# A change to a kernel

A Trainium2 kernel in raw Bass. Each change is traced through the code before it is run; then its result is given, and at the end why.

## The inputs

From the reference program:

~~~python
kernel_name = 'mk_xattn_ffn_d4_seqx_r8_1e4b64'
~~~

The reference program's inputs, by name, type and shape:

~~~text
x: float32 [4, 256, 256]
ctx_1024: float32 [4, 256, 128]
L0_xattn_Wq: float32 [256, 2048]
L0_xattn_Wk: float32 [128, 2048]
L0_xattn_Wv: float32 [128, 2048]
L0_xattn_Wo: float32 [2048, 256]
L0_xattn_gq: float32 [128]
L0_xattn_gk: float32 [128]
L0_ffn_w_gate: float32 [1024, 256]
L0_ffn_w_up: float32 [1024, 256]
L0_ffn_w_down: float32 [256, 1024]
L1_xattn_Wq: float32 [128, 128]
L1_xattn_bq: float32 [128]
L1_xattn_Wk: float32 [128, 128]
L1_xattn_bk: float32 [128]
L1_ffn_w_gate: float32 [1024, 256]
L1_ffn_w_up: float32 [1024, 256]
L1_ffn_w_down: float32 [256, 1024]
L2_xattn_Wq: float32 [256, 256]
L2_xattn_bq: float32 [256]
L2_xattn_Wk: float32 [128, 256]
L2_xattn_bk: float32 [256]
L2_xattn_Wv: float32 [128, 256]
L2_xattn_bv: float32 [256]
L2_xattn_Wkv_dca: float32 [128, 512]
L2_xattn_bkv_dca: float32 [512]
L2_xattn_qn_w: float32 [16]
L2_xattn_qn_b: float32 [16]
L2_xattn_kn_w: float32 [16]
L2_xattn_kn_b: float32 [16]
L2_xattn_kn_dca_w: float32 [16]
L2_xattn_kn_dca_b: float32 [16]
L2_xattn_Wo: float32 [256, 256]
L2_xattn_bo: float32 [256]
L2_ffn_lut: float32 [16]
L2_ffn_gate_idx: int32 [688, 256]
L2_ffn_up_idx: int32 [688, 256]
L2_ffn_down_idx: int32 [256, 688]
L3_xattn_in_proj_w: float32 [256, 128]
L3_xattn_conv_w: float32 [256, 1, 4]
L3_xattn_conv_b: float32 [256]
L3_xattn_x_proj_w: float32 [40, 256]
L3_xattn_dt_proj_w: float32 [256, 8]
L3_xattn_dt_proj_b: float32 [256]
L3_xattn_A_log: float32 [256, 16]
L3_xattn_D: float32 [256]
L3_ffn_SU_ug: float32 [256]
L3_ffn_SU_dp: float32 [1024]
L3_ffn_Wscale_ug: float32 [2048]
L3_ffn_Wscale_dp: float32 [256]
L3_ffn_W_up: float32 [1024, 256]
L3_ffn_W_gate: float32 [1024, 256]
L3_ffn_W_down: float32 [256, 1024]
~~~

## The kernel

This version passes the check below. Parts that the changes do not touch are left out, as marked.

~~~python
from contextlib import ExitStack
import concourse.bass as bass
from concourse import mybir
F32 = mybir.dt.float32
BF16 = mybir.dt.bfloat16
FP8 = mybir.dt.float8e4
I32 = mybir.dt.int32
U32 = mybir.dt.uint32
ALU = mybir.AluOpType
ACT = mybir.ActivationFunctionType
AX = mybir.AxisListType
P = 128
B, S, DIM, CDIM = 4, 256, 256, 128
T = B * S
NT = T // P
TPH = NT // 2
HALF = T // 2
KD = DIM // P
H0, D0 = 16, 128
FF = 1024
FC = FF // P
# ... lines 22 to 26 left out
STK = 6 * HD2
HPB = 4
VW = 2 * (HD2 + 1)
NST, DTR, TAPS = 16, 8, 4
LN_EPS, RMS_EPS, QK_EPS = 1e-5, 1e-5, 1e-6
EXPO = 0x7F800000
TINY = 2.0 ** -100
BLK = 32
# ... lines 35 to 42 left out
def build(nc, a, out, stop=99):
    with ExitStack() as ctx:
        def sb(name, shape, dt=F32):
            return ctx.enter_context(nc.sbuf_tensor(name, shape, dt))
        def sem(name):
            return ctx.enter_context(nc.semaphore(name))
        PS = ctx.enter_context(nc.psum_tensor("PS", [P, 8, 512], F32))
        def bank(i):
            return PS[:, i, :]
        PRJ = PS[:, 0:2, :].rearrange("p a n -> p (a n)")
        S_BANK, PT_BANK, O_BANK, W_BANK, SSM_BANK = 2, 4, 5, 6, 7
        X = sb("X", [P, NT, DIM])
        xn = sb("xn", [P, TPH, DIM])
# ... lines 56 to 62 left out
        identb = sb("identb", [P, P], BF16)
        ones = sb("ones", [P, P])
        ctxT = sb("ctxT", [P, T])
        regA = sb("regA", [P, 14336])
# ... lines 67 to 99 left out
        QP = 3 * FF * KD // (H0 // 2 - 2)
# ... lines 101 to 137 left out
        raw0 = regC[:, 0:3 * FF * KD]
        mx_am = sb("mx_am", [P, QP // BLK])
        mx_s = sb("mx_s", [P, QP // BLK])
        mx_i = sb("mx_i", [P, QP // BLK])
        wn0 = raw0.bitcast(BF16).rearrange("p (s two n) -> p s two n", two=2, n=QP)[:, :, 0, :]
        wgT0, wuT0, wdT0 = tD(KD, FF, dt=BF16), tD(KD, FF, dt=BF16), tD(FC, DIM, dt=BF16)
        tA = carve(regA)
        xv = tA(TPH, DIM)
        x8 = tA(TPH, DIM, dt=FP8)
        xq = [tA(TPH, DIM, dt=BF16) for _ in range(2)]
        xqT = [tA(KD, HALF, dt=BF16) for _ in range(2)]
        sg0 = [tA(512) for _ in range(2)]
        h0 = [tA(FF) for _ in range(2)]
# ... lines 151 to 159 stand in the diff
        AT = tA(2, B, S)
        bq1, bk1 = sb("bq1", [P, 1]), sb("bk1", [P, 1])
        nb1, ls1 = sb("nb1", [P, B, 2]), sb("ls1", [P, B, 2])
        tB = carve(regB)
        wf_g, wf_u, wf_d = tB(KD, FF), tB(KD, FF), tB(FC, DIM)
        hT = tB(FC, HALF)
        sgf = [tB(HALF) for _ in range(2)]
# ... lines 167 to 173 left out
        V2flat = tA(NT * H2 * VW + P)
        V2 = V2flat[:, 0:NT * H2 * VW].rearrange("p (t h w) -> p t h w", t=NT, h=H2)
        pT2 = [tA(2, S) for _ in range(3)]
        tB = carve(regB)
        qf = tB(NT, H2, HD2)
        qs = tB(NT, H2, HD2)
# ... lines 180 to 204 left out
        LP = (2 * NG + ND) // LUT_PIECES
        spare = [xnT[:, :, :].rearrange("p k t -> p (k t)")[:, i * LP:(i + 1) * LP] for i in range(3)]
        spare += [tC(LP) for _ in range(3)] + [tB(LP), ctxT[:, 0:LP]]
        lut_m, lut_b0, lut_alt, lutC, lutD = [v.bitcast(I32) for v in spare[0:3]], spare[3], spare[4:6], spare[6], spare[7]
# ... lines 209 to 213 left out
        bf = [tA(FC, DIM) for _ in range(2)]
# ... lines 215 to 217 left out
        xhT = tA(KD, HALF)
        su_ug, su_dp, ws3 = sb("su_ug", [P, KD]), sb("su_dp", [P, FC]), sb("ws3", [P, 2 * FC])
        ld_x, ld_ctx, ld_c, ld_s = sem("ld_x"), sem("ld_ctx"), sem("ld_c"), sem("ld_s")
        w0_ld, wo_ld = [sem("w0_ld0"), sem("w0_ld1")], [sem("wo_ld0"), sem("wo_ld1")]
        const_set, identb_set, sel_set = sem("const_set"), sem("identb_set"), sem("sel_set")
        dvc, plc, acc_ = sem("dve_chain"), sem("pool_chain"), sem("act_chain")
        ln_mv, ln_rstd, ln_xn, xn_free, ln_T, xnT_done = (
            sem(n) for n in ("ln_mv", "ln_rstd", "ln_xn", "xn_free", "ln_T", "xnT_done"))
        kv_mm, q_mm, kT_tr, ss_mm = sem("kv_mm"), sem("q_mm"), sem("kT_tr"), sem("ss_mm")
        v_evac, kraw_done, q_evac, kT_evac = sem("v_evac"), sem("kraw_done"), sem("q_evac"), sem("kT_evac")
        ksq_done, kss_done, rk_done, kn_done = sem("ksq_done"), sem("kss_done"), sem("rk_done"), sem("kn_done")
        qsq_done, qss_done, rq_done = sem("qsq_done"), sem("qss_done"), sem("rq_done")
        s_mm, nb_done, exp_done, rl_done = sem("s_mm"), sem("nb_done"), sem("exp_done"), sem("rl_done")
        t_mm, pt_evac, o_mm, o_evac, w_mm, w_add = (
            sem(n) for n in ("t_mm", "pt_evac", "o_mm", "o_evac", "w_mm", "w_add"))
        ssm_mm, ssm_use, dA_done, scan_done, prod_done, y_done = (
            sem(n) for n in ("ssm_mm", "ssm_use", "dA_done", "scan_done", "prod_done", "y_done"))
        in_mm, in_evac, conv_done, u_done, xp_mm, xp_used, dtl_done, dt_mm, dt_used, sp_e, sp_z, sp_w_done, dt_done, bc_done, du_done, An_done = (
            sem(n) for n in ("in_mm", "in_evac", "conv_done", "u_done", "xp_mm", "xp_used", "dtl_done", "dt_mm",
                             "dt_used", "sp_e", "sp_z", "sp_w_done", "dt_done", "bc_done", "du_done", "An_done"))
        ld_raw, ld_1, ld_f1, ld_2, ld_i2, ld_3, ld_f3 = (
# ... lines 239 to 246 stand in the diff
        guf_mm, siluf, gated, df_mm, df_add = (sem(n) for n in ("guf_mm", "siluf", "gated", "df_mm", "df_add"))
        kv2_mm, kv2_out, v2_done, ctr2, sq2, var2, dev2 = (sem(n) for n in ("kv2_mm", "kv2_out", "v2_done", "ctr2", "sq2", "var2", "dev2"))
        stk_f, stk_h, stk_r, stk_m, stk_done, stk_tr, stk_out, shift_set, v2_set = (
            sem(n) for n in ("stk_f", "stk_h", "stk_r", "stk_m", "stk_done", "stk_tr", "stk_out", "shift_set", "v2_set"))
        q2_mm, q2_out, s2_mm, max2, mxs_done, mx_tr, mxT_done, st_mm, exp2, o2_mm, o2_norm, co_tr, coT_done, wo2_mm, wo2_add = (
            sem(n) for n in ("q2_mm", "q2_out", "s2_mm", "max2", "mxs_done", "mx_tr", "mxT_done", "st_mm", "exp2", "o2_mm",
                             "o2_norm", "co_tr", "coT_done", "wo2_mm", "wo2_add"))
        lut_bits, lut_leaf, lut_pick, sx_done, z_done, z_tr, z_add, bf_done, hw_mm, wd3_done, hs3_done, xh_mm, xh_out = (
            sem(n) for n in ("lut_bits", "lut_leaf", "lut_pick", "sx_done", "z_done", "z_tr", "z_add", "bf_done", "hw_mm", "wd3_done",
                             "hs3_done", "xh_mm", "xh_out"))
        stored = sem("stored")
        TRANSPOSED = [0, 1, 4, 5, 6, 7, 8, 9, 10, 11, 14, 15]
        def xn_read(n):
            if n in TRANSPOSED:
                return xnT_done, TRANSPOSED.index(n) + 1
            return (q8_done, QX[n - 2] + 1) if n in (2, 3) else (sx_done, n - 11)
        FCH = [FC, C2, FC]
# ... lines 264 to 273 left out
        def _(sp):
            sp.dma_start(ctxT[:, :], a["ctxT"]).then_inc(ld_ctx, 16)
            sp.dma_start(inwT[:], a["inwT"]).then_inc(ld_ctx, 16)
            sp.dma_start(X[:, :, :], a["x"].rearrange("(t p) d -> p t d", p=P)).then_inc(ld_x, 16)
# ... lines 278 to 305 left out
            sp.dma_start(bq1[:, :], a["bq1"]).then_inc(ld_1, 16)
            sp.dma_start(bk1[:, :], a["bk1"]).then_inc(ld_1, 16)
            sp.dma_start(ln2[:, :, :], a["ln2"].rearrange("(o n) d -> o n d", o=1).to_broadcast([P, 6, HD2])).then_inc(ld_2, 16)
            sp.dma_start(mask[:, :], a["mask"]).then_inc(ld_2, 16)
            sp.dma_start(lut[:, :], a["lut"].to_broadcast([P, LUT])).then_inc(ld_i2, 16)
            for tile, name in ((su_ug, "su_ug"), (su_dp, "su_dp"), (ws3, "ws3")):
                sp.dma_start(tile[:, :], a[name]).then_inc(ld_3, 16)
            sp.wait_ge(kT_tr, H0)
            sp.wait_ge(ss_mm, H0)
            sp.dma_start(wq1, a["wq1"]).then_inc(ld_1, 16)
            sp.dma_start(wk1, a["wk1"]).then_inc(ld_1, 16)
            sp.wait_ge(wt_out, 6)
# ... lines 318 to 322 left out
            for tile, name, n in ((bkv2[:, 0:DIM], "bk2", DIM), (bkv2[:, DIM:], "bv2", DIM), (bdca2, "bdca2", 2 * DIM),
                                  (bq2, "bq2", DIM), (bo2, "bo2", DIM)):
                sp.dma_start(tile, a[name].to_broadcast([P, n])).then_inc(ld_2, 16)
            sp.dma_start(shift0, a["shift"]).then_inc(ld_2, 16)
            sp.wait_ge(d0_mm, NT)
# ... lines 328 to 337 left out
            sp.dma_start(wsd, a["wsd"].to_broadcast([P, DIM])).then_inc(ld_f3, 16)
# ... lines 339 to 341 left out
            for t in range(NT):
                sp.dma_start(out.rearrange("(t p) d -> p t d", p=P)[:, t, :], X[:, t, :]).then_inc(stored, 16)
            sp.wait_ge(stored, 16 * NT)
        @block.gpsimd
        def _(pool):
            chain = [0]
            def link(ins, base=0):
                chain[0] += 1
                ins.then_inc(plc, 1)
                pool.wait_ge(plc, base + chain[0])
# ... lines 352 to 373 left out
            def query_scale(h, par):
                pool.wait_ge(qss_done, h + 1)
                pool.tensor_tensor(rq[par][:, :], qss[:, :], neghalf[:, 0:NT], ALU.pow).then_inc(rq_done, 1)
# ... lines 377 to 395 left out
            with pool.Fori(1, H0 // 2 - 1) as hp:
                for par in range(2):
                    project_k(hp * 2 + (par + 1))
                    project_q(hp * 2 + (par + 1), 1 - par)
                    scan_sum(hp * 2 + (par - 2))
            project_k(H0 - 1)
            scan_sum(H0 - 4)
# ... lines 403 to 427 stand in the diff
                    pool.wait_ge(x1_mm, NT)
                    pool.memset(V2flat, 0.0).then_inc(v2_set, 1)
                    pool.wait_ge(v2_set, 1)
                    pool.memset(V2.rearrange("p (b two) h w -> p b two h w", two=2)[:, :, 0, :, HD2:HD2 + 1], 1.0).then_inc(v2_set, 1)
                if n == 7:
                    pool.wait_ge(ld_2, 16 * 13)
                    pool.wait_ge(kv2_out, 12)
                    pool.tensor_tensor(shiftw, shift0[:, 0:H2].unsqueeze(2).to_broadcast([STK, H2, S]),
                                       shift0[:, H2:].unsqueeze(1).to_broadcast([STK, H2, S]), ALU.mult).then_inc(shift_set, 1)
# ... lines 437 to 439 left out
            for st in range(3):
                step = 1 << st
                src = bf[st % 2].rearrange("p (g two s) n -> p g two s n", two=2, s=step)
                dst = bf[(st + 1) % 2].rearrange("p (g two s) n -> p g two s n", two=2, s=step)
                for g in range(FC // (2 * step)):
                    pool.tensor_tensor(dst[:, g, 0, :, :], src[:, g, 0, :, :], src[:, g, 1, :, :], ALU.add).then_inc(bf_done, 1)
                    pool.tensor_tensor(dst[:, g, 1, :, :], src[:, g, 0, :, :], src[:, g, 1, :, :], ALU.subtract).then_inc(bf_done, 1)
                pool.wait_ge(bf_done, sum(FC // (1 << k) for k in range(st + 1)))
# ... lines 448 to 452 left out
        def _(act):
            def ln_out(n):
                act.wait_ge(ln_T, TRANSPOSED.index(n) + 1)
                for k in range(KD):
                    last = act.copy(xnT[:, k, (n % 2) * HALF:(n % 2 + 1) * HALF], bank(k))
                last.then_inc(xnT_done, 1)
            act.wait_ge(const_set, 3)
            for c in range(2):
                for b2 in range(2):
                    act.wait_ge(in_mm, 2 * c + b2 + 1)
                    act.copy(xpad[:, c, 2 * b2:2 * b2 + 2, TAPS - 1:], bank(4 + 2 * c + b2).rearrange("p (b l) -> p b l", b=2)).then_inc(in_evac, 1)
# ... lines 464 to 466 left out
            act.copy(sel[:, :, :], sel0.unsqueeze(2).to_broadcast([96, 2 * NST, P])).then_inc(sel_set, 1)
            for c in range(2):
                act.wait_ge(conv_done, c + 1)
                act.activation(u3[:, c, :, :], prod[:, c, :, :], ACT.Silu, bias=convb[:, c:c + 1]).then_inc(u_done, 1)
            def scan_prepare(s):
                if s == 0:
                    for i in range(2):
                        act.wait_ge(xp_mm, i + 1)
                        act.copy(dtl[:, i * 512:(i + 1) * 512], bank(SSM_BANK)[0:DTR, :]).then_inc(dtl_done, 1)
                elif s <= 2:
                    c = s - 1
                    for i in range(2):
                        act.wait_ge(dt_mm, 2 * c + i + 1)
                        act.activation(dt3[:, c, 2 * i:2 * i + 2, :], bank(SSM_BANK).rearrange("p (b l) -> p b l", b=2),
                                       ACT.Identity, bias=dtb[:, c:c + 1]).then_inc(dt_used, 1)
                elif s == 3:
# ... lines 483 to 485 left out
                    act.activation(sp_y[:, :, :, :], sp_y[:, :, :, :], ACT.Exp, scale=-1.0).then_inc(sp_e, 1)
                    act.activation(A3[:, :, :], A3[:, :, :], ACT.Exp).then_inc(sp_e, 1)
                    act.wait_ge(bc_done, 2)
                    for i, name in enumerate(("wg0", "wu0", "wd0")):
                        act.dma_start(raw0[:, i * FF * KD:(i + 1) * FF * KD], a[name]).then_inc(ld_raw, 16)
                elif s == 4:
                    act.wait_ge(sp_z, 1)
                    act.activation(sp_w[:, :, :, :], sp_y[:, :, :, :], ACT.Square, scale=0.5).then_inc(sp_w_done, 1)
# ... lines 494 to 500 left out
            def query_out(h, par):
                act.wait_ge(q_mm, h + 1)
                act.copy(qT[par][:, :], PRJ).then_inc(q_evac, 1)
            def key_out(h, par):
                act.wait_ge(kT_tr, h + 1)
                act.activation(kT[par][:, :], PRJ, ACT.Copy, scale=gqk[:, 0:1]).then_inc(kT_evac, 1)
            def decay(n):
                act.wait_ge(scan_done, n + 1)
                for c in range(2):
                    act.activation(dA[:, c, :, 1:], dt3[:, c, :, 1:], ACT.Exp,
                                   scale=A3[:, c, bass.ds(n, 1)]).then_inc(dA_done, 1)
            def exp_scores(g, par, b):
                act.wait_ge(nb_done, g + 1)
                i = b % 2
                for q in range(2):
                    act.activation(p0[i][:, q, :], bank(S_BANK + i)[:, q * S:(q + 1) * S], ACT.Exp,
                                   bias=nb0[:, i, q:q + 1], scale=rq[par][:, 2 * b + q:2 * b + q + 1],
                                   accum_out=ls0[:, b, q:q + 1]).then_inc(exp_done, 1)
            def probs_out(g, i):
                act.wait_ge(t_mm, g + 1)
                act.copy(pT0[i][:, :, :], bank(PT_BANK).rearrange("p (k q) -> p k q", k=2)).then_inc(pt_evac, 1)
            def heads_out(g, i):
                act.wait_ge(o_mm, g + 1)
                act.copy(oT0[i][:, :], bank(O_BANK)[:, 0:S]).then_inc(o_evac, 1)
# ... lines 525 to 528 left out
            def pair(hp, first, last):
                for par in range(2):
                    h = hp * 2 + par
                    more = not (last and par == 1)
                    for b in range(B):
# ... lines 534 to 537 left out
                        if not (first and s < 2):
                            heads_out(hp * 8 + (s - 2), b % 2)
                        exp_scores(g, par, b)
                        if first:
                            scan_prepare(s)
                        elif last:
                            if b % 2 == 0:
# ... lines 545 to 550 stand in the diff
                            elif b == 2:
# ... lines 552 to 557 stand in the diff
            pair(H0 // 2 - 1, False, True)
# ... lines 559 to 580 stand in the diff
                act.copy(xqT[hf].rearrange("p k t -> p (k t)"), bank(0).bitcast(BF16)).then_inc(xqT_done, 1)
            def hidden_out(tt):
                act.wait_ge(hq_tr, tt + 1)
                act.copy(hqT[tt % 2].rearrange("p c t -> p (c t)"), bank(1).bitcast(BF16)).then_inc(hqT_done, 1)
            x_out(0)
            for tt in range(NT):
                for nb in range(2):
                    i = 2 * tt + nb
                    act.wait_ge(gu0_mm, i + 1)
                    if i >= 2:
                        act.wait_ge(h0_done, i - 1)
                    act.activation(sg0[nb], bank(2 + nb), ACT.Silu).then_inc(silu0, 1)
# ... lines 593 to 603 stand in the diff
                act.wait_ge(stk_f, b + 1)
                if b:
                    act.wait_ge(stk_tr, 4 * b)
                for at in (slice(0, 4, 3), slice(5, 6)):
                    n = 2 if at.step else 1
                    last = act.copy(kparts[:, :, at, :], kf2.unsqueeze(2).to_broadcast([P, 2 * H2, n, HD2]))
                last.then_inc(stk_h, 1)
            def keys_step(i):
# ... lines 612 to 615 left out
                if i % 4 == 3 and b < B:
                    act.wait_ge(stk_r, b + 1)
                    act.copy(kparts[:, :, 1:5:3, :], ks2.unsqueeze(2).to_broadcast([P, 2 * H2, 2, HD2])).then_inc(stk_m, 1)
# ... lines 619 to 621 left out
            def stack_out(j, c):
                b = j % B
                act.wait_ge(stk_tr, 4 * j + c + 1)
                src = bank(c % 2).bitcast(BF16)[0:STK, :].rearrange("p (h t) -> p h t", h=HPB)
                heads = slice(HPB * c, HPB * c + HPB)
                act.copy(ksT[:, heads, b * S:(b + 1) * S] if j < B else qsT[b % 2][:, heads, :], src).then_inc(stk_out, 1)
            def ffn(f):
                for hf in range(2):
                    if f == 2:
                        for k in range(KD):
                            act.wait_ge(xh_mm, 2 * hf + k + 1)
                            act.activation(xhT[:, k, :], bank(6 + k), ACT.Copy, scale=1.0 / DIM ** 0.5).then_inc(xh_out, 1)
                    for c in range(FCH[f]):
                        i = CB[2 * f + hf] + c
                        rows = min(P, INTER2 - c * P) if f == 1 else P
# ... lines 637 to 645 left out
                        act.activation(sgf[i % 2][0:rows, :], bank(2 + i % 2)[0:rows, :], ACT.Silu, scale=gain).then_inc(siluf, 1)
# ... lines 647 to 661 left out
            def stack_parts(b):
# ... lines 663 to 667 left out
                wide = lambda v, n: v[:, 2 * b:2 * b + 2].rearrange("p t h d -> p (t h) d").unsqueeze(2).to_broadcast([P, 2 * H2, n, HD2])
                act.copy(parts[:, :, 0:3, :], wide(qf, 3)).then_inc(stk_h, 1)
                act.wait_ge(stk_r, j + 1)
                act.copy(parts[:, :, 3:5, :], wide(qs, 2)).then_inc(stk_m, 1)
            def maxima_out(b):
                act.wait_ge(mx_tr, b + 1)
                act.copy(mxT[b % 2], bank(0).bitcast(BF16)[0:STK, 0:S]).then_inc(mxT_done, 1)
            def lut_leaves(i, k):
# ... lines 676 to 679 left out
                to = (w2[:, i * LP:(i + 1) * LP], lutC, lutD, lutC)[k]
# ... lines 681 to 691 left out
            for b in range(B + 1):
                for h in range(H2 if b < B else COT2 + 1):
                    i = b * H2 + h
                    if b < B:
# ... lines 696 to 698 left out
                        act.activation(pT2[i % 3].rearrange("p k q -> p (k q)"), bank(4 + i % 2), ACT.Exp,
                                       scale=float(HD2) ** -0.5).then_inc(exp2, 1)
# ... lines 701 to 706 left out
                    if h == COT2 and b:
                        act.wait_ge(co_tr, b)
                        act.copy(coT, bank(1).rearrange("p (k q) -> p k q", k=2)).then_inc(coT_done, 1)
# ... lines 710 to 713 left out
            for hf in range(2):
                act.wait_ge(ln_xn, 13 + hf)
                act.activation(sx, xn[:, :, :], ACT.Silu).then_inc(sx_done, 1)
# ... lines 717 to 719 left out
        def _(dve):
            chain = [0]
            base = [0]
            def link(ins):
                chain[0] += 1
                ins.then_inc(dvc, 1)
                dve.wait_ge(dvc, base[0] + chain[0])
# ... lines 727 to 759 left out
            def scan_prepare(s):
                if s == 3:
                    for i in range(2):
                        dve.wait_ge(xp_mm, 2 + i + 1)
                        cols = slice(i * 512, (i + 1) * 512)
                        src = bank(SSM_BANK)[0:96, :]
# ... lines 766 to 817 left out
            def probs_sum(g, b):
                dve.wait_ge(exp_done, g * 2 + 2)
                dve.reciprocal(ls0[:, b, :], ls0[:, b, :]).then_inc(rl_done, 1)
# ... lines 821 to 849 left out
            blocks = lambda v: v.rearrange("p (n k) -> p n k", k=BLK)
            def quantize_weights(hp, s):
                part = raw0[:, bass.ds(hp * QP - QP, QP)]
                wide = lambda v: v[:, :].unsqueeze(2).to_broadcast([P, QP // BLK, BLK])
# ... lines 854 to 868 left out
                elif s == 7:
                    to = raw0.bitcast(BF16)[:, bass.ds(hp * (2 * QP) - 2 * QP, QP)]
                    dve.tensor_tensor(blocks(to), blocks(part), wide(mx_s), ALU.mult).then_inc(mxw_done, 1)
            LINKS = 2 * (B + 2) + 10
            def pair(hp, first, last):
                for par in range(2):
                    h = hp * 2 + par
                    more = not (last and par == 1)
                    for b in range(B):
# ... lines 878 to 898 left out
                        if more and b == 2:
# ... lines 900 to 904 left out
                        if more:
# ... lines 906 to 912 left out
                                query_ss(h + 1)
            pair(0, True, False)
            dve.wait_ge(ld_raw, 48)
            with dve.Fori(1, H0 // 2 - 1) as hp:
                start = chain[0]
                base[0] = hp * LINKS - LINKS
                pair(hp, False, False)
# ... lines 920 to 955 stand in the diff
            def softmax1_sums(b):
                dve.wait_ge(exp1, 2 * b + 2)
                link(dve.reciprocal(ls1[:, b, :], ls1[:, b, :]))
                for q in range(2):
                    last = dve.tensor_scalar(p1[b][:, q, :], p1[b][:, q, :], ls1[:, b, q:q + 1], None, ALU.mult)
# ... lines 961 to 987 stand in the diff
            dve.wait_ge(d0_add, NT)
            layer_norm(5)
            for td in range(TPH):
                attend1_add(td)
            dve.wait_ge(x1_add, TPH)
            layer_norm(6)
            for td in range(TPH, NT):
                attend1_add(td)
            gain = lambda i, n: ln2[:, i, :].unsqueeze(1).to_broadcast([P, n * H2, HD2])
            rows_of = lambda v: v.rearrange("p t h d -> p (t h) d")
            def center(v, mean, n):
                link(dve.tensor_reduce(mean, v, AX.X, ALU.add))
                link(dve.tensor_scalar(mean, mean, 1.0 / HD2, None, ALU.mult))
                return dve.tensor_tensor(v, v, mean.unsqueeze(3).to_broadcast([P, n, H2, HD2]), ALU.subtract)
            def variance(sq, n):
                link(dve.tensor_reduce(m2[:, 0:n, :], sq, AX.X, ALU.add))
                dve.tensor_scalar(m2[:, 0:n, :], m2[:, 0:n, :], 1.0 / HD2, QK_EPS, ALU.mult, ALU.add).then_inc(var2, 1)
            def over_deviation(v, n):
                link(dve.reciprocal(r2[:, 0:n, :], r2[:, 0:n, :]))
                link(dve.tensor_tensor(v, v, r2[:, 0:n, :].unsqueeze(3).to_broadcast([P, n, H2, HD2]), ALU.mult))
            def ones_of_odd_tiles():
# ... lines 1009 to 1011 left out
                for b in range(B):
                    for k, at in enumerate((HD2, VW - 1)):
                        dve.tensor_scalar(even[:, b, 1, :, at], even[:, b, 0, :, HD2], mask[:, k:k + 1], None, ALU.mult)
            def keys_step(i):
# ... lines 1016 to 1021 left out
                if i % 4 == 0:
                    for j in range(3):
                        dve.wait_ge(kv2_mm, 3 * b + j + 1)
                        src, bias = bank((0, 1, 6)[j]), bkv2 if j < 2 else bdca2
                        split = "p (h s d) -> p s h d" if j < 2 else "p (s h d) -> p s h d"
                        src, bias = (w.rearrange(split, s=2, h=H2) for w in (src, bias))
# ... lines 1028 to 1054 left out
            def ffn(f):
                for hf in range(2):
                    m = 2 * f + hf
                    for c in range(FCH[f]):
                        i = CB[m] + c
                        rows = min(P, INTER2 - c * P) if f == 1 else P
# ... lines 1061 to 1073 left out
                    if f == 0 and hf == 0:
                        dve.wait_ge(x1_add, NT)
                    if f == 1 and hf == 0:
                        dve.wait_ge(wo2_add, B)
                    if f == 2 and hf == 0:
                        dve.wait_ge(z_add, NT)
# ... lines 1080 to 1083 left out
                    for t in range(TPH):
# ... lines 1085 to 1087 left out
                        dve.tensor_tensor(X[:, tile, :], X[:, tile, :], bank(6 + td % 2)[:, 0:DIM], ALU.add).then_inc(df_add, 1)
# ... lines 1089 to 1096 left out
            def queries(hf):
                half = slice(TPH * hf, TPH * hf + TPH)
                dst, heads = qf[:, half], rows_of(qf[:, half])
# ... lines 1100 to 1106 left out
                center(dst, m2[:, 0:TPH, :], TPH).then_inc(ctr2, 1)
# ... lines 1108 to 1113 left out
            def maxima(b, h):
# ... lines 1115 to 1118 left out
                dve.tensor_reduce(mxf[:, :, h, 1], sc[:, :, MAIN:], AX.X, ALU.max).then_inc(max2, 1)
# ... lines 1120 to 1127 left out
            def normalise(b, g):
# ... lines 1129 to 1134 left out
                to = co[:, :, HPB * g:HPB * g + HPB, :]
                wide = [P, 2, HPB, HD2]
# ... lines 1137 to 1233 left out
        def _(pe):
# ... lines 1235 to 1250 left out
            def scan_prepare(s, i):
                if s == 0 or s == 3:
# ... lines 1253 to 1259 left out
                    lo, rows = (0, DTR) if s == 0 else (DTR, 96)
# ... lines 1261 to 1272 left out
            def project_kv(h, par, j):
                if j == 0:
                    pe.wait_ge(w0_ld[par], (h - par) * (16 * 4 // 2) + 16 * 4)
                    if not first_one(h):
                        pe.wait_ge(kT_evac, h)
# ... lines 1278 to 1299 left out
            def query_norms(h):
                pe.wait_ge(qsq_done, h + 1)
                if not first_one(h):
                    pe.wait_ge(o_evac, h * 4 - 2)
# ... lines 1304 to 1307 left out
            def scores(g, h, par, b):
                if b == 0:
                    pe.wait_ge(kT_evac, h + 1)
# ... lines 1311 to 1324 left out
            def heads(g, par, b, seen):
                pe.wait_ge(pt_evac, g + 1)
                if not first_one(g):
                    pe.wait_ge(o_evac, g)
# ... lines 1329 to 1334 left out
            def output(g, par, b):
                pe.wait_ge(o_evac, g + 1)
# ... lines 1337 to 1344 left out
            def broadcast_state(n, i):
                pe.wait_ge(ssm_use, n * 4 + (i + 1))
                col = n + (NST if i >= 2 else 0)
                pe.matmul(bank(SSM_BANK), sel[:, bass.ds(col, 1), :].rearrange("k a p -> k (a p)"),
                          bc3[:, (i % 2) * HALF:(i % 2 + 1) * HALF],
# ... lines 1350 to 1359 left out
            def pair(hp, first, last):
                for par in range(2):
                    h = hp * 2 + par
                    more = not (last and par == 1)
                    for b in range(B):
# ... lines 1365 to 1369 left out
                        n = H0 - 4 + 2 * par + b // 2 if last else hp * 2 + (par - 2)
                        if first:
                            scan_prepare(s, 0)
                        elif last:
                            broadcast_state(n, b % 2 * 2)
                        elif b < 2:
                            broadcast_state(n, b)
                        if not (first and s < 2):
                            heads(hp * 8 + (s - 2), par if b >= 2 else 1 - par, (b + 2) % B, h + 1)
                        if not (first and s < 3):
# ... lines 1380 to 1385 stand in the diff
                            elif b == 2:
                                project_q(h + 1, 1 - par)
                            else:
                                transpose_k(h + 1)
                                if not first and not last:
                                    broadcast_state(n, b)
                                query_norms(h + 1)
                        if first:
# ... lines 1394 to 1399 stand in the diff
            pair(H0 // 2 - 1, False, True)
            G = 4 * H0
# ... lines 1402 to 1438 stand in the diff
                pe.wait_ge(deq_done, QX[hf] + 1)
                if hf:
                    pe.wait_ge(at_out, 3)
                for k in range(KD):
                    for t in range(TPH):
                        last = pe.transpose(bank(0).bitcast(BF16)[:, k * HALF + t * P:k * HALF + (t + 1) * P],
                                            xq[hf][:, t, k * P:(k + 1) * P], identb[:, :])
                last.then_inc(xq_tr, 1)
            def ffn0_gate_up(tt):
                pe.wait_ge(xqT_done, tt // TPH + 1)
                for nb in range(2):
                    i = 2 * tt + nb
                    if i >= 2:
                        pe.wait_ge(h0_done, i - 1)
                    for w, to in ((wgT0, 2 + nb), (wuT0, 4 + nb)):
                        for k in range(KD):
                            last = pe.matmul(bank(to), xqT[tt // TPH][:, k, (tt % TPH) * P:(tt % TPH + 1) * P],
                                             w[:, k, nb * 512:(nb + 1) * 512], start=k == 0, stop=k == KD - 1)
                    last.then_inc(gu0_mm, 1)
            def attention1_transpose(b):
                pe.wait_ge(pn1, b + 1)
                if b == 3:
                    pe.wait_ge(xqT_done, 2)
                elif b:
                    pe.wait_ge(at_out, b)
                for k in range(2):
                    for q in range(2):
                        last = pe.transpose(bank(0)[:, k * S + q * P:k * S + (q + 1) * P], p1[b][:, q, k * P:(k + 1) * P], ident[:, :])
                last.then_inc(at_tr, 1)
            def ffn0_down(tt):
                pe.wait_ge(deq_done, QH[tt] + 1)
                if tt:
                    pe.wait_ge(hqT_done, tt)
                for c in range(FC):
                    last = pe.transpose(bank(1).bitcast(BF16)[:, c * P:(c + 1) * P], hq[tt % 2][:, c * P:(c + 1) * P], identb[:, :])
                last.then_inc(hq_tr, 1)
                pe.wait_ge(hqT_done, tt + 1)
                if tt >= 2:
                    pe.wait_ge(d0_add, tt - 1)
                for c in range(FC):
                    last = pe.matmul(bank(6 + tt % 2)[:, 0:DIM], hqT[tt % 2][:, c, :], wdT0[:, c, :], start=c == 0, stop=c == FC - 1)
# ... lines 1480 to 1497 stand in the diff
                    td = TPH * hf + t
                    if td >= 2:
                        pe.wait_ge(x1_add, td - 1)
                    for k in range(KD):
                        last = pe.matmul(bank(6 + td % 2)[:, 0:DIM], xnT[:, k, td * P:(td + 1) * P], AT[:, k, td // 2, :],
                                         start=k == 0, stop=k == KD - 1)
# ... lines 1504 to 1506 left out
            pe.wait_ge(d0_add, NT)
# ... lines 1508 to 1510 left out
            def stack_transpose(j, c):
# ... lines 1512 to 1515 left out
                for h in range(HPB):
                    for t in range(2):
                        last = pe.transpose(bank(c % 2).bitcast(BF16)[0:STK, h * S + t * P:h * S + (t + 1) * P],
                                            (kstk if j < B else stk[j % 2])[:, t, HPB * c + h, :], identb[:, :])
                last.then_inc(stk_tr, 1)
            def keys_values(b):
# ... lines 1522 to 1525 left out
                for j in range(3):
                    t = 2 * b + min(j, 1)
                    pe.matmul(bank((0, 1, 6)[j]), ctxT[:, t * P:(t + 1) * P], wkv2 if j < 2 else wdca2,
# ... lines 1529 to 1536 left out
            def ffn(f, ld, wg, wu, wd, nch):
                n0 = (6, 10, 14)[f]
                hid = INTER2 if f == 1 else FF
                for hf in range(2):
                    m = 2 * f + hf
                    src = xnT[:, :, hf * HALF:(hf + 1) * HALF]
                    pe.wait_ge(xnT_done, TRANSPOSED.index(n0 + hf) + 1)
                    if f == 2:
                        if hf:
                            pe.wait_ge(df_add, TPH * m)
                        for k in range(KD):
                            pe.matmul(bank(6 + k), hs3[0], src[:, 0, :], start=True, stop=False)
                            pe.matmul(bank(6 + k), hs3[1 + k], src[:, 1, :], start=False, stop=True).then_inc(xh_mm, 1)
                        pe.wait_ge(xh_out, 2 * hf + 2)
                        src = xhT
                    for c in range(nch):
                        i = CB[m] + c
                        rows = min(P, hid - c * P)
# ... lines 1555 to 1569 left out
                    for t in range(TPH):
# ... lines 1571 to 1577 left out
                        for c in range(nch):
                            rows = min(P, hid - c * P)
# ... lines 1580 to 1586 left out
            pe.wait_ge(x1_add, NT)
# ... lines 1588 to 1590 left out
            pe.wait_ge(x1_add, NT)
# ... lines 1592 to 1616 left out
            def shifted(b, h):
# ... lines 1618 to 1622 left out
                for k in range(2):
                    to = bank(4 + i % 2)[:, k * S:(k + 1) * S]
# ... lines 1625 to 1788 left out
~~~

## The check

Each version is built for the chip and then run in the instruction-level simulator with its race detector on. The run must end, and the outputs must be finite and agree with the reference within bounds. A version can fail by a data race, a semaphore race, a deadlock, NaN or inf, wrong values, a read of memory that it has not written, or a refusal by the build. The simulator fills memory that was never written with NaN and refuses most reads of bytes that still belong to an earlier tile.

## Change 1, to the kernel above

~~~diff
--- before.py
+++ after.py
@@ -151,9 +151,9 @@
         h8 = [tA(FF, dt=FP8) for _ in range(2)]
         hq = [tA(FF, dt=BF16) for _ in range(2)]
         hqT = [tA(FC, P, dt=BF16) for _ in range(2)]
-        sc8 = [mx_s, sb("mx_t", [P, BLK])]
-        QX = [0, 3]
-        QH = [tt + 1 if tt < 2 else tt + 2 for tt in range(NT)]
+        inv8, sc8 = [mx_i, sb("mx_i1", [P, BLK])], [mx_s] + [sb(f"mx_s{i}", [P, BLK]) for i in (1, 2)]
+        QX = [0, 2]
+        QH = [1] + [tt + 2 for tt in range(1, NT)]
         wq1, wk1 = tA(P), tA(P)
         q1T, k1T = tA(T), tA(T)
         p1 = [tA(2, S) for _ in range(2)] + [q1T[:, i * 2 * S:(i + 1) * 2 * S].rearrange("p (q k) -> p q k", q=2) for i in range(2)]
@@ -239,8 +239,8 @@
             sem(n) for n in ("ld_raw", "ld_1", "ld_f1", "ld_2", "ld_i2", "ld_3", "ld_f3"))
         mxw_done, wt_tr, wt_out = (
             sem(n) for n in ("mxw_done", "wt_tr", "wt_out"))
-        q8_done, deq_done, xq_tr, xqT_done, gu0_mm, silu0, h0_done, hq_tr, hqT_done, d0_mm, d0_add = (
-            sem(n) for n in ("q8_done", "deq_done", "xq_tr", "xqT_done", "gu0_mm", "silu0", "h0_done", "hq_tr",
+        sc8_done, v8_done, q8_done, deq_done, xq_tr, xqT_done, gu0_mm, silu0, h0_done, hq_tr, hqT_done, d0_mm, d0_add = (
+            sem(n) for n in ("sc8_done", "v8_done", "q8_done", "deq_done", "xq_tr", "xqT_done", "gu0_mm", "silu0", "h0_done", "hq_tr",
                              "hqT_done", "d0_mm", "d0_add"))
         qk1_mm, qk1_out, e1_mm, nb1_done, exp1, pn1, at_tr, at_out, x1_mm, x1_add = (
             sem(n) for n in ("qk1_mm", "qk1_out", "e1_mm", "nb1_done", "exp1", "pn1", "at_tr", "at_out", "x1_mm", "x1_add"))
@@ -403,25 +403,32 @@
             project_q(H0 - 1, 1)
             for n in range(H0 - 3, H0):
                 scan_sum(n)
-            def dequantize(i, dst, f8, n):
+            blocks = lambda v: v.rearrange("p (n k) -> p n k", k=BLK)
+            wide = lambda s: s[:, :].unsqueeze(2).to_broadcast([P, BLK, BLK])
+            rows = lambda v: v.rearrange("p t d -> p (t d)")
+            def in_units(tt):
+                pool.wait_ge(sc8_done, tt + 1)
+                pool.tensor_tensor(blocks(h0[tt % 2]), blocks(h0[tt % 2]), wide(inv8[tt % 2]), ALU.mult).then_inc(v8_done, 1)
+            def dequantize(i, dst, f8, scale):
                 pool.wait_ge(q8_done, i + 1)
-                pool.tensor_tensor(dst.rearrange("p (n k) -> p n k", k=BLK), f8.rearrange("p (n k) -> p n k", k=BLK),
-                                   sc8[i % 2][:, 0:n].unsqueeze(2).to_broadcast([P, n, BLK]), ALU.mult).then_inc(deq_done, 1)
-            rows = lambda v: v.rearrange("p t d -> p (t d)")
+                pool.tensor_tensor(blocks(dst), blocks(f8), wide(scale), ALU.mult).then_inc(deq_done, 1)
             def hidden(tt):
                 if tt >= 2:
                     pool.wait_ge(hq_tr, tt - 1)
-                dequantize(QH[tt], hq[tt % 2], h8[tt % 2], FF // BLK)
+                dequantize(QH[tt], hq[tt % 2], h8[tt % 2], sc8[tt % 3])
             ln_pow(2)
-            dequantize(QX[0], rows(xq[0]), rows(x8), TPH * DIM // BLK)
+            dequantize(QX[0], rows(xq[0]), rows(x8), sc8[2])
+            in_units(0)
+            in_units(1)
             hidden(0)
-            hidden(1)
             ln_pow(3)
-            dequantize(QX[1], rows(xq[1]), rows(x8), TPH * DIM // BLK)
+            dequantize(QX[1], rows(xq[1]), rows(x8), sc8[2])
             for tt in range(2, NT):
-                hidden(tt)
-                if tt == 5:
+                in_units(tt)
+                hidden(tt - 1)
+                if tt == 6:
                     ln_pow(4)
+            hidden(NT - 1)
             for n in range(5, 10):
                 ln_pow(n)
                 if n == 6:
@@ -545,6 +552,12 @@
                                 decay(H0 - 4 + 2 * par + b // 2)
                         elif b == 0:
                             decay(hp * 2 + (par - 2))
+                        if not more:
+                            if b < 3:
+                                weights_out(2 * b)
+                                weights_out(2 * b + 1)
+                            else:
+                                qk1_out_(0)
                         if more:
                             if b < 2:
                                 value_out(h + 1, 1 - par, b)
@@ -552,6 +565,18 @@
                                 query_out(h + 1, 1 - par)
                             else:
                                 key_out(h + 1, 1 - par)
+            def weights_out(k):
+                i, j = k // 2, k % 2
+                act.wait_ge(wt_tr, k + 1)
+                src = bank(j).bitcast(BF16)
+                if i < 2:
+                    act.copy((wgT0, wuT0)[i][:, j, :], src).then_inc(wt_out, 1)
+                else:
+                    act.copy(wdT0[:, 4 * j:4 * j + 4, :], src.rearrange("p (c n) -> p c n", c=4)).then_inc(wt_out, 1)
+            def qk1_out_(i):
+                act.wait_ge(ld_1, 16 * 4)
+                act.wait_ge(qk1_mm, i + 1)
+                act.activation((q1T, k1T)[i], PRJ, ACT.Identity, bias=(bq1, bk1)[i][:, 0:1]).then_inc(qk1_out, 1)
             pair(0, True, False)
             with act.Fori(1, H0 // 2 - 1) as hp:
                 pair(hp, False, False)
@@ -559,22 +584,12 @@
             probs_out(4 * H0 - 1, 1)
             heads_out(4 * H0 - 2, 0)
             heads_out(4 * H0 - 1, 1)
-            for i, (dst, n) in enumerate(((wgT0, KD), (wuT0, KD), (wdT0, FC))):
-                for j in range(2):
-                    act.wait_ge(wt_tr, 2 * i + j + 1)
-                    src = bank(2 + j).bitcast(BF16)
-                    to = dst[:, j, :] if n == KD else dst[:, 4 * j:4 * j + 4, :]
-                    act.copy(to, src if n == KD else src.rearrange("p (c n) -> p c n", c=4)).then_inc(wt_out, 1)
-            act.wait_ge(ld_1, 16 * 4)
-            for i, (dst, bias) in enumerate(((q1T, bq1), (k1T, bk1))):
-                act.wait_ge(qk1_mm, i + 1)
-                act.activation(dst, PS[:, 2 + 2 * i:4 + 2 * i, :].rearrange("p a n -> p (a n)"), ACT.Identity,
-                               bias=bias[:, 0:1]).then_inc(qk1_out, 1)
+            qk1_out_(1)
             act.wait_ge(e1_mm, B)
             for b in range(B):
                 act.wait_ge(nb1_done, b + 1)
                 for q in range(2):
-                    act.activation(p1[b][:, q, :], bank(2 + b)[:, q * S:(q + 1) * S], ACT.Exp,
+                    act.activation(p1[b][:, q, :], bank(b)[:, q * S:(q + 1) * S], ACT.Exp,
                                    bias=nb1[:, b, q:q + 1], accum_out=ls1[:, b, q:q + 1]).then_inc(exp1, 1)
             def x_out(hf):
                 act.wait_ge(xq_tr, hf + 1)
@@ -593,11 +608,12 @@
                 if 1 <= tt <= B:
                     act.wait_ge(at_tr, tt)
                     act.copy(AT[:, :, tt - 1, :], bank(0).rearrange("p (k q) -> p k q", k=2)).then_inc(at_out, 1)
-                if tt:
-                    hidden_out(tt - 1)
+                if tt >= 2:
+                    hidden_out(tt - 2)
                 if tt == 3:
                     x_out(1)
-            hidden_out(NT - 1)
+            for tt in (NT - 2, NT - 1):
+                hidden_out(tt)
             ln_out(4)
             ln_out(5)
             def keys_high(b):
@@ -920,36 +936,49 @@
                 assert chain[0] - start == LINKS, (chain[0] - start, LINKS)
             base[0] = LINKS * (H0 // 2 - 3)
             pair(H0 // 2 - 1, False, True)
+            def energy_max(b):
+                dve.wait_ge(e1_mm, b + 1)
+                dve.tensor_reduce(nb1[:, b, :], bank(b).rearrange("p (q k) -> p q k", q=2), AX.X, ALU.max,
+                                  negate=True).then_inc(nb1_done, 1)
             add_out(4 * H0 - 3, 1)
             dve.wait_ge(w_add, 4 * H0 - 2)
             layer_norm(2)
             add_out(4 * H0 - 2, 2)
             add_out(4 * H0 - 1, 3)
-            def quantize(i, src, v, f8, n):
-                am, scale, inv = mx_am[:, 0:n], sc8[i % 2][:, 0:n], mx_i[:, 0:n]
-                wide = lambda s: s.unsqueeze(2).to_broadcast([P, n, BLK])
-                link(dve.tensor_reduce(am, blocks(src), AX.X, ALU.max, apply_absolute_value=True))
-                link(dve.tensor_scalar(am.bitcast(I32), am.bitcast(I32), EXPO, None, ALU.bitwise_and))
-                if i >= 2:
-                    dve.wait_ge(deq_done, i - 1)
-                link(dve.tensor_scalar(scale, am, TINY, 16.0, ALU.max, ALU.mult))
-                link(dve.reciprocal(inv, scale))
-                link(dve.tensor_tensor(blocks(v), blocks(src), wide(inv), ALU.mult))
+            def block_scales(src, scale, inv):
+                link(dve.tensor_reduce(mx_am[:, :], blocks(src), AX.X, ALU.max, apply_absolute_value=True))
+                link(dve.tensor_scalar(mx_am[:, :].bitcast(I32), mx_am[:, :].bitcast(I32), EXPO, None, ALU.bitwise_and))
+                link(dve.tensor_scalar(scale[:, :], mx_am[:, :], TINY, 16.0, ALU.max, ALU.mult))
+                return dve.reciprocal(inv[:, :], scale[:, :])
+            def round_values(v, f8):
                 dve.tensor_scalar(f8, v, 7.5 / 64, -7.5 / 64, ALU.min, ALU.max, saturate=False).then_inc(q8_done, 1)
             def quantize_x(hf):
+                rows = lambda v: v.rearrange("p t d -> p (t d)")
                 dve.wait_ge(ln_xn, 3 + hf)
                 if hf:
                     dve.wait_ge(deq_done, 1)
-                rows = lambda v: v.rearrange("p t d -> p (t d)")
-                quantize(QX[hf], rows(xn[:, :, :]), rows(xv), rows(x8), TPH * DIM // BLK)
+                    dve.wait_ge(v8_done, 2)
+                link(block_scales(rows(xn[:, :, :]), sc8[2], inv8[1]))
+                link(dve.tensor_tensor(blocks(rows(xv)), blocks(rows(xn[:, :, :])),
+                                       inv8[1][:, :].unsqueeze(2).to_broadcast([P, BLK, BLK]), ALU.mult))
+                round_values(rows(xv), rows(x8))
             def ffn0_gated(tt):
+                if tt >= 2:
+                    dve.wait_ge(q8_done, QH[tt - 2] + 1)
                 for nb in range(2):
                     i = 2 * tt + nb
                     dve.wait_ge(silu0, i + 1)
                     ins = dve.tensor_tensor(h0[tt % 2][:, nb * 512:(nb + 1) * 512], sg0[nb], bank(4 + nb), ALU.mult)
                     ins.then_inc(h0_done, 1)
                 dve.wait_ge(h0_done, 2 * tt + 2)
-                quantize(QH[tt], h0[tt % 2], h0[tt % 2], h8[tt % 2], FF // BLK)
+                if tt >= 2:
+                    dve.wait_ge(deq_done, QX[1] + 1 if tt == 2 else QH[tt - 3] + 1)
+                block_scales(h0[tt % 2], sc8[tt % 3], inv8[tt % 2]).then_inc(sc8_done, 1)
+            def ffn0_round(tt):
+                dve.wait_ge(v8_done, tt + 1)
+                if tt >= 2:
+                    dve.wait_ge(deq_done, QH[tt - 2] + 1)
+                round_values(h0[tt % 2], h8[tt % 2])
             def ffn0_add(tt):
                 dve.wait_ge(d0_mm, tt + 1)
                 dve.tensor_tensor(X[:, tt, :], X[:, tt, :], bank(6 + tt % 2)[:, 0:DIM], ALU.add).then_inc(d0_add, 1)
@@ -961,27 +990,29 @@
                 last.then_inc(pn1, 1)
             quantize_x(0)
             for b in range(B):
-                dve.wait_ge(e1_mm, b + 1)
-                dve.tensor_reduce(nb1[:, b, :], bank(2 + b).rearrange("p (q k) -> p q k", q=2), AX.X, ALU.max,
-                                  negate=True).then_inc(nb1_done, 1)
+                energy_max(b)
             dve.wait_ge(y_done, NST + 1)
             for c in range(2):
                 dve.scalar_tensor_tensor(y3[:, c, :, :], u3[:, c, :, :], D3[:, c:c + 1], y3[:, c, :, :],
                                          ALU.mult, ALU.add).then_inc(y_done, 1)
+            for b in range(B):
+                softmax1_sums(b)
             for tt in range(NT):
                 ffn0_gated(tt)
-                if tt < B:
-                    softmax1_sums(tt)
+                if tt:
+                    ffn0_round(tt - 1)
                 if tt == 1:
                     dve.wait_ge(w_add, 4 * H0)
                     layer_norm(3)
                     quantize_x(1)
-                if tt:
-                    ffn0_add(tt - 1)
-                if tt == 5:
+                if tt >= 3:
+                    ffn0_add(tt - 3)
+                if tt == 6:
                     dve.wait_ge(d0_add, TPH)
                     layer_norm(4)
-            ffn0_add(NT - 1)
+            ffn0_round(NT - 1)
+            for tt in range(NT - 3, NT):
+                ffn0_add(tt)
             def attend1_add(td):
                 dve.wait_ge(x1_mm, td + 1)
                 dve.tensor_tensor(X[:, td, :], X[:, td, :], bank(6 + td % 2)[:, 0:DIM], ALU.add).then_inc(x1_add, 1)
@@ -1380,6 +1411,12 @@
                             output(hp * 8 + (s - 3), par if b >= 3 else 1 - par, (b + 1) % B)
                         if not first and not last and b == 2:
                             broadcast_state(n, b)
+                        if not more:
+                            if b < 3:
+                                weights_transpose(2 * b)
+                                weights_transpose(2 * b + 1)
+                            else:
+                                project1(0)
                         if more:
                             if b < 2:
                                 project_kv(h + 1, 1 - par, b)
@@ -1394,6 +1431,31 @@
                             scan_prepare(s, 1)
                         elif last:
                             broadcast_state(n, b % 2 * 2 + 1)
+            def weights_transpose(k):
+                i, j = k // 2, k % 2
+                if k == 0:
+                    pe.wait_ge(mxw_done, H0 // 2 - 2)
+                    pe.wait_ge(identb_set, 1)
+                    pe.wait_ge(kT_evac, H0)
+                if i:
+                    pe.wait_ge(wt_out, k - 1)
+                for o in range(FC):
+                    if i < 2:
+                        w = wn0[:, 2 * i + o // 4, (o % 4) * DIM + j * P:(o % 4) * DIM + (j + 1) * P]
+                    else:
+                        c = 4 * j + o // 2
+                        w = wn0[:, 2 * i + o % 2, c * P:(c + 1) * P]
+                    last = pe.transpose(bank(j).bitcast(BF16)[:, o * P:(o + 1) * P], w, identb[:, :])
+                last.then_inc(wt_tr, 1)
+            def project1(i):
+                pe.wait_ge(ld_1, 16 * 4)
+                if i:
+                    pe.wait_ge(qk1_out, 1)
+                else:
+                    pe.wait_ge(wt_out, 6)
+                for j in range(2):
+                    last = pe.matmul(bank(j), (wq1, wk1)[i], ctxT[:, j * HALF:(j + 1) * HALF], start=True, stop=True)
+                last.then_inc(qk1_mm, 1)
             pair(0, True, False)
             with pe.Fori(1, H0 // 2 - 1) as hp:
                 pair(hp, False, False)
@@ -1402,37 +1464,15 @@
             probs_transpose(G - 1, 1)
             heads(G - 2, 1, 2, H0)
             output(G - 3, 1, 1)
+            project1(1)
             heads(G - 1, 1, 3, H0)
             output(G - 2, 1, 2)
             output(G - 1, 1, 3)
-            pe.wait_ge(mxw_done, H0 // 2 - 2)
+            pe.wait_ge(qk1_out, 2)
             pe.wait_ge(exp_done, 2 * G)
-            pe.wait_ge(identb_set, 1)
-            for i, n in enumerate((KD, KD, FC)):
-                w = lambda o, c: wn0[:, 2 * i + o // 4, (o % 4) * DIM + c * P:(o % 4) * DIM + (c + 1) * P] if n == KD else \
-                    wn0[:, 2 * i + o, c * P:(c + 1) * P]
-                for j in range(2):
-                    if i:
-                        pe.wait_ge(wt_out, 2 * (i - 1) + j + 1)
-                    dst = bank(2 + j).bitcast(BF16)
-                    for o in range(FC):
-                        if n == KD:
-                            last = pe.transpose(dst[:, o * P:(o + 1) * P], w(o, j), identb[:, :])
-                        else:
-                            c = 4 * j + o // 2
-                            last = pe.transpose(dst[:, o * P:(o + 1) * P], w(o % 2, c), identb[:, :])
-                    last.then_inc(wt_tr, 1)
-            pe.wait_ge(wt_out, 6)
-            pe.wait_ge(o_evac, G)
-            pe.wait_ge(ld_1, 16 * 4)
-            for i, w in enumerate((wq1, wk1)):
-                for j in range(2):
-                    last = pe.matmul(bank(2 + 2 * i + j), w, ctxT[:, j * HALF:(j + 1) * HALF], start=True, stop=True)
-                last.then_inc(qk1_mm, 1)
-            pe.wait_ge(qk1_out, 2)
             for b in range(B):
                 for q in range(2):
-                    last = pe.matmul(bank(2 + b)[:, q * S:(q + 1) * S], q1T[:, (2 * b + q) * P:(2 * b + q + 1) * P],
+                    last = pe.matmul(bank(b)[:, q * S:(q + 1) * S], q1T[:, (2 * b + q) * P:(2 * b + q + 1) * P],
                                      k1T[:, b * S:(b + 1) * S], start=True, stop=True)
                 last.then_inc(e1_mm, 1)
             def x_transpose(hf):
@@ -1480,18 +1520,18 @@
                 last.then_inc(d0_mm, 1)
             pe.wait_ge(w_add, G)
             pe.wait_ge(ssm_use, 4 * NST + 1)
-            pe.wait_ge(kT_evac, H0)
+            pe.wait_ge(exp1, 2 * B)
             x_transpose(0)
-            pe.wait_ge(exp1, 2 * B)
             for tt in range(NT):
                 ffn0_gate_up(tt)
                 if 1 <= tt <= B:
                     attention1_transpose(tt - 1)
-                if tt:
-                    ffn0_down(tt - 1)
+                if tt >= 2:
+                    ffn0_down(tt - 2)
                 if tt == 3:
                     x_transpose(1)
-            ffn0_down(NT - 1)
+            for tt in (NT - 2, NT - 1):
+                ffn0_down(tt)
             def attend1(hf):
                 pe.wait_ge(xnT_done, 3 + hf)
                 for t in range(TPH):
~~~

### Trace

1. Hunks in order.
 - Buffers: `inv8=[mx_i,mx_i1]`, `sc8=[mx_s,mx_s1,mx_s2]`, `QX=[0,2]`, `QH=[1,3,4,...,9]`.
 - Semaphores: `sc8_done`, `v8_done` added.
 - Pool: `in_units` multiplies h0 in place; `hidden` runs one tile later; `ln_pow(4)` at tt=6.
 - Act pair: `weights_out(0..5)` and `qk1_out_(0)` in the last head.
 - Act helpers: banks 0 and 1 replace 2..5.
 - Act tail: exponentials read `bank(b)`; `hidden_out` lags two tiles.
 - DVE: `energy_max` on banks 0..3, `block_scales`, `ffn0_round`, softmax before the loop, adds lag three.
 - PE pair and helpers: `weights_transpose`, `project1`.
 - PE tail: the old block goes; `project1(1)`, e1 in banks 0..3.
 - PE FFN: `ffn0_down` lags two; the `kT_evac` wait moves.

2. Shapes. QP = 3*1024*2/(8-2) = 1024, so `mx_s`, `mx_i` and `mx_am` are [P,32], and BLK is 32. FF//BLK and TPH*DIM//BLK are both 32, so `wide` and `blocks` agree. `mx_t` goes and three [P,32] tiles come: 256 bytes more per partition, too small to sum. Pool operands are all SBUF, as GpSimd requires.

3. Do the indices match the increments? DVE emits q8 as x0, round(0) at tt=1, x1, round(1) at tt=2, round(2) and so on: 0,1,2,3,4..9. Pool emits deq as x0, hidden(0), x1, hidden(1)..hidden(7): the same. For `xn_read`, n=2 gives 1 and n=3 gives 3, each after the multiply that reads xn was linked. Closed.

4. First trips of the FFN. x0: q8=1, deq=1, `x_transpose(0)`, xqT_done=1, gate_up(0). gated(0) gives h0_done=2 and sc8_done=1; `in_units(0)` gives v8=1. gate_up(1) waits h0_done 1 and 2. gated(1) gives sc8_done=2, then round(0) waits v8 1 and gives q8=2. Pool passes `in_units(1)` (v8=2) and `hidden(0)`, then `ln_pow(3)`, while DVE is in `layer_norm(3)`. `quantize_x(1)` waits deq 1 and v8 2; q8=3 and pool makes deq=3. No cycle.

5. Middle trip, tt=4. gated(4) waits q8 `QH[2]+1`=5, given by round(2) at tt=3, then deq `QH[1]+1`=4, given by pool at tt=2 in `hidden(1)`. round(3) waits v8 4 and deq `QH[1]+1`=4. add(1) waits d0_mm 2, from down(1) in PE trip 3. PE trip 4 runs down(2), which waits `d0_add` 1: add(0) at DVE tt=3. Closed.

6. Trip 6 and the end. DVE runs gated(6), round(5), add(3), so d0_add reaches 4, then `layer_norm(4)`. Pool needs `in_units(6)` (sc8_done 7), `hidden(5)` (q8 `QH[5]+1`=8, hq_tr 4 from down(3) in PE trip 5), then `ln_pow(4)`. All precede. At the end round(7) precedes add(5), and down(6) waits d0_add 5 from add(4) at trip 7; down(7) waits 6 from add(5). It ends.

7. Is a scale overwritten early? sc8[2] carries x0, x1, then tt=2. The second write waits deq 1, the third deq 3. For tt>=3, deq `QH[tt-3]+1` covers the same slot. inv8[1] is used by x0 (linked), tt=1, x1 (v8 2), tt=3 (round(1) waited v8 2). inv8[tt%2] at tt is covered by round(tt-2) waiting v8 tt-1. h0[tt%2] is covered by q8 `QH[tt-2]+1`; h8 by deq `QH[tt-2]+1`. Same-engine reads after writes on the Vector engine can be stale with no semaphore between (the Trainium skill's VectorE page): here each `link` waits, and h0 is awaited through h0_done and v8_done. Closed.

8. Bank 0 in the FFN. At PE trip 3: attention_transpose(2) after at_out 2, down(1), then `x_transpose(1)` after at_out 3. Act trip 3 copies AT 2, runs hidden_out(1), then x_out(1). PE trip 4 transposes b=3 after xqT_done 2. hqT slots: hidden_out(tt) waits hq_tr tt+1, issued after down(tt-2)'s matmuls; matmuls complete in program order (TensorE page). Closed.

9. Weight transposes in the last head. Banks 0 and 1 are PRJ, whose last reader is `key_out(15)` at par 0, b=3; k=0 waits `kT_evac` 16. mxw_done reaches 6, once per loop trip. k=2 waits wt_out 1, k=3 waits 2, and so on to k=5 waiting 4: each is the copy out of that bank. The slab arithmetic 2*i+o//4 and 2*i+o%2 equals the old one. Act trip b calls `exp_scores` and `decay` before `weights_out`, and PE reaches the transposes after heads(s-2) and output(s-3), whose act partners come earlier. No printed cycle.

10. project1. `project1(0)` waits wt_out 6, all in by act b=2, and ld_1 64. SP issues wq1 and wk1 after kT_tr 16 and ss_mm 16, which par 0 of that pair gives. `project1(1)` waits qk1_out 1; e1 waits qk1_out 2. Act takes qk1_out_(1) after heads_out(63), for which PE issues heads(63) after project1(1), with no dependence back. Closed.

11. Banks 2..5 after the removed waits. e1 in banks 2 and 3 waits `exp_done` 2G, and each exponential follows the nb_done maximum. Banks 4 and 5 are next written by gate_up: heads(G-1) waits pt_evac G, and `output(G-1)` waits o_evac G. So the dropped `o_evac, G` is still covered. Bank 6: w_add G; bank 7: ssm_use. x_transpose(0) waits exp1 8, which covers banks 0..3. p1[2] and p1[3] lie on q1T, and act waits e1_mm 4 before writing them. Closed.

12. Earlier writes into shared SBUF. In regA the offsets are wq1 8960, q1T 9216..10240, k1T to 11264, ending with AT at 14336. q1T is now written in trip 7 and wgT0, wuT0, wdT0 from trip 4 of the last pair. Which main-loop tiles stand there is in lines left out. kT_evac 16 shows head 15's projections finished, and act's own exp_scores(63) precedes q1T's write, so scores are read. SP's `wait_ge(wt_out, 6)` also passes earlier now, before the last heads; the destinations and further waits in lines 318 to 322 are left out. All wn0 reads are done by then, so refilling raw0 is safe. This remains open and not a finding.

13. Weighing. Every printed count, slot and bank closes, and there is no cycle. The riskiest printed access is gate_up into banks 4 and 5 without the old o_evac wait; `pe.wait_ge(o_evac, g + 1)` in `output(G-1)` closes it. The residual risk is a data race through hidden overlays of the moved wgT0, q1T or SP loads. Forecast: the version should pass.

Verdict before the run: it passes the check (chance of passing: 71 in 100).

### Result

The version passed the check.

## Why change 1 passed

A near version failed with a data race:

~~~text
RaceCondition: Single-core race (core 0)
WRITE(regA) without proper synchronization with prior op READ(regA) which is DVE instruction #765, but this WRITE is only synchronized with DVE instructions through #763.
Prior Instruction I-2458 : DVE TensorScalarPtr wait:S[deq_done]>=5 out=[dt.float8e4@regA_set+25600:[[57344, 128], [1, 1024]]] in=[dt.float32@regA_set+4352:[[14336, 128], [1, 1024]], 0.1171875, -0.1171875] op0=AluOpType.min reverse0=False op1=AluOpType.max reverse1=False apply_transpose=False is_tensor_scalar_addr=False is_scalar_tensor_tensor=False is_tensor_tensor_scan=False negate_second_output=False  update:S[q8_done]++1
[cut]
~~~

From that version to this one:

~~~diff
--- before.py
+++ after.py
@@ -964,4 +964,6 @@
                 round_values(rows(xv), rows(x8))
             def ffn0_gated(tt):
+                if tt >= 2:
+                    dve.wait_ge(q8_done, QH[tt - 2] + 1)
                 for nb in range(2):
                     i = 2 * tt + nb
@@ -994,10 +996,10 @@
                 dve.scalar_tensor_tensor(y3[:, c, :, :], u3[:, c, :, :], D3[:, c:c + 1], y3[:, c, :, :],
                                          ALU.mult, ALU.add).then_inc(y_done, 1)
+            for b in range(B):
+                softmax1_sums(b)
             for tt in range(NT):
                 ffn0_gated(tt)
                 if tt:
                     ffn0_round(tt - 1)
-                if 1 <= tt <= B:
-                    softmax1_sums(tt - 1)
                 if tt == 1:
                     dve.wait_ge(w_add, 4 * H0)
~~~

The easiest break is the reuse of `h0[tt % 2]` by two Vector instructions two tiles apart. `ffn0_round(tt - 1)` now runs after `ffn0_gated(tt)`, so its read of h0 follows that tile's `link` waits, and the next h0 write into the slot comes at the top of `ffn0_gated(tt + 1)`, in trips 2 to 5 before any new link. The line `dve.wait_ge(q8_done, QH[tt - 2] + 1)` closes it: round(tt-2) increments `q8_done` to exactly that value.

The near version lacks that line. Its message names the reader: input regA+4352 is `h0[0]`, output byte 25600 is `h8[0]`, and `deq_done>=5` is `QH[2] + 1`, so it is round(4), DVE #765. The writer is not named; in the code the next write of `h0[0]` after round(4) is the first multiply of gated(6). Rounds 0 to 3 were followed by `softmax1_sums(tt - 1)`, whose `link` covered them by accident; trip 5 had none, which is why tile 4 failed first. The passing version moves the sums out of the loop, and the explicit wait orders every reuse of an h0 slot.

The rule, from the message: the checker wants a Vector write ordered after an earlier Vector read of the same bytes, by a wait or an explicit drain, even though both are on one engine. The Trainium skill's VectorE page reports stale same-engine reads after writes. Chip effect: not run.

The trace in hindsight. The forecast was right. Step 7 decided it with "h0[tt%2] is covered by q8 `QH[tt-2]+1`", the same line whose absence made the near version race, though the step spent few words on it. Recounted: q8 and deq run x0, 0, x1, 1, 2 and on, so `QH[2] + 1` is 5 and `QH[5] + 1` is 8; `q1T` starts at 9216; the two extra [P,32] tiles are 256 bytes. Step 12 rested on left-out lines about the main-loop tiles under q1T and the weight copies, and on the loads behind `wt_out`; the pass settles that doubt for the simulator only. Step 9's "No printed cycle" is likewise confirmed by the run ending.

To carry over. When a read of a double-buffered tile is moved later on its engine, past the chained waits that used to follow it, check that the next write to that slot has its own wait on that read's completion, at the first tile where no incidental wait lies between.
